# Weighted neighbour aggregation regrouped into wide chunk matmuls, with the partial-sum selection and evacuation done on the vector engine

A Trainium2 kernel in raw Bass, reviewed for correctness before it was run.

## The reference

~~~python
import numpy as np
import jax
import jax.numpy as jnp
def _softmax(x, axis=-1):
    return jax.nn.softmax(x, axis=axis)
def _gelu(x):
    return jax.nn.gelu(x, approximate=True)
def _silu(x):
    return jax.nn.silu(x)
def _sigmoid(x):
    return jax.nn.sigmoid(x)
def _layernorm(x, axis=-1, eps=1e-05):
    m = jnp.mean(x, axis=axis, keepdims=True)
    v = jnp.var(x, axis=axis, keepdims=True)
    return (x - m) / jnp.sqrt(v + eps)
def _scatter_add(tgt, idx, src, axis=0):
    return tgt.at[idx].add(src)
def _segment_sum(src, seg, n):
    return jax.ops.segment_sum(src, seg, n)
kernel_name = 'mk_adj_resnorm_d2_adj_r2_151f9c'
def setup_inputs(seed: int=0):
    np.random.seed(seed)
    _w = jnp.asarray
    def _rec_inputs():
        import jax
        import jax.numpy as jnp
        _gk = jax.random.key(seed)
        x = -0.003407 + 1.001 * jax.random.normal(jax.random.fold_in(_gk, 1), (64, 128, 128), jnp.float32)
        _a = jax.random.bernoulli(jax.random.fold_in(_gk, 2), 0.125, (64, 128, 128))
        _a = jnp.logical_or(_a, jnp.swapaxes(_a, -1, -2))
        _a = jnp.logical_or(_a, jnp.eye(128, dtype=bool))
        _af = _a.astype(jnp.float32)
        _af = _af * jax.random.uniform(jax.random.fold_in(_gk, 3), (64, 128, 128), jnp.float32, 0.05, 1)
        adj = _af
        return (x, adj)
    x, adj = _rec_inputs()
    def _L0_gnn_setup():
        import jax, jax.numpy as jnp
        import numpy as np
        B, S, H, HID = (1, 512, 128, 128)
        LN_EPS = 1e-05
        def _layernorm(y, gamma, beta):
            mu = jnp.mean(y, axis=-1, keepdims=True)
            var = jnp.mean(jnp.square(y - mu), axis=-1, keepdims=True)
            return (y - mu) * jax.lax.rsqrt(var + LN_EPS) * gamma + beta
        key = jax.random.key(seed)
        ks = jax.random.split(key, 8)
        x = jax.random.normal(ks[0], (B, S, H), dtype=jnp.float32)
        adj = jax.random.uniform(ks[1], (B, S, S), dtype=jnp.float32)
        W1 = jax.random.normal(ks[2], (2 * H, HID), dtype=jnp.float32) / np.sqrt(2 * H)
        b1 = jnp.zeros((HID,), dtype=jnp.float32)
        W2 = jax.random.normal(ks[3], (HID, HID), dtype=jnp.float32) / np.sqrt(HID)
        b2 = jnp.zeros((HID,), dtype=jnp.float32)
        gamma = jnp.ones((HID,), dtype=jnp.float32)
        beta = jnp.zeros((HID,), dtype=jnp.float32)
        return {'x': x, 'adj': adj, 'W1': W1, 'b1': b1, 'W2': W2, 'b2': b2, 'gamma': gamma, 'beta': beta}
    _L0_gnn_all = _L0_gnn_setup()
    _L0_gnn_in = {k: v for k, v in _L0_gnn_all.items() if k in ('W1', 'b1', 'W2', 'b2', 'gamma', 'beta')}
    del _L0_gnn_all
    def _L1_gnn_setup():
        import jax, jax.numpy as jnp
        import numpy as np
        C = 128
        key = jax.random.key(seed)
        k_h, k_A, k_Ww, k_Wb, k_aw, k_ab = jax.random.split(key, 6)
        B, N = (8, 1024)
        h = jax.random.normal(k_h, (B, N, C), dtype=jnp.float32)
        A = jax.random.uniform(k_A, (B, N, N), dtype=jnp.float32)
        lim_W = 1.0 / np.sqrt(C)
        W_w = jax.random.uniform(k_Ww, (C, C), minval=-lim_W, maxval=lim_W, dtype=jnp.float32)
        W_b = jax.random.uniform(k_Wb, (C,), minval=-lim_W, maxval=lim_W, dtype=jnp.float32)
        lim_a = 1.0 / np.sqrt(2 * C)
        a_w = jax.random.uniform(k_aw, (2 * C,), minval=-lim_a, maxval=lim_a, dtype=jnp.float32)
        a_b = jax.random.uniform(k_ab, (), minval=-lim_a, maxval=lim_a, dtype=jnp.float32)
        return {'h': h, 'A': A, 'W_w': W_w, 'W_b': W_b, 'a_w': a_w, 'a_b': a_b}
    _L1_gnn_all = _L1_gnn_setup()
    _L1_gnn_in = {k: v for k, v in _L1_gnn_all.items() if k in ('W_w', 'W_b', 'a_w', 'a_b')}
    del _L1_gnn_all
    return {'x': x, 'adj': adj, 'L0_gnn_W1': _L0_gnn_in['W1'], 'L0_gnn_b1': _L0_gnn_in['b1'], 'L0_gnn_W2': _L0_gnn_in['W2'], 'L0_gnn_b2': _L0_gnn_in['b2'], 'L0_gnn_gamma': _L0_gnn_in['gamma'], 'L0_gnn_beta': _L0_gnn_in['beta'], 'L1_gnn_W_w': _L1_gnn_in['W_w'], 'L1_gnn_W_b': _L1_gnn_in['W_b'], 'L1_gnn_a_w': _L1_gnn_in['a_w'], 'L1_gnn_a_b': _L1_gnn_in['a_b']}
def reference(x, adj, L0_gnn_W1, L0_gnn_b1, L0_gnn_W2, L0_gnn_b2, L0_gnn_gamma, L0_gnn_beta, L1_gnn_W_w, L1_gnn_W_b, L1_gnn_a_w, L1_gnn_a_b):
    import jax
    import jax.numpy as jnp
    def _L0_gnn_ref(x, adj, W1, b1, W2, b2, gamma, beta):
        import jax, jax.numpy as jnp
        import numpy as np
        B, S, H, HID = (1, 512, 128, 128)
        LN_EPS = 1e-05
        def _layernorm(y, gamma, beta):
            mu = jnp.mean(y, axis=-1, keepdims=True)
            var = jnp.mean(jnp.square(y - mu), axis=-1, keepdims=True)
            return (y - mu) * jax.lax.rsqrt(var + LN_EPS) * gamma + beta
        hi = jnp.einsum('bsh,hk->bsk', x, W1[:H])
        hj = jnp.einsum('bsh,hk->bsk', x, W1[H:])
        h = jax.nn.relu(hi[:, :, None, :] + hj[:, None, :, :] + b1)
        y = jnp.einsum('bijk,kl->bijl', h, W2) + b2
        y = _layernorm(y, gamma, beta)
        out = jnp.einsum('bij,bijh->bih', adj, y)
        return out
    def _L1_gnn_ref(h, A, W_w, W_b, a_w, a_b):
        import jax, jax.numpy as jnp
        import numpy as np
        C = 128
        Wh = jnp.einsum('bnc,dc->bnd', h, W_w) + W_b
        si = Wh @ a_w[:C]
        sj = Wh @ a_w[C:]
        s = si[:, :, None] + sj[:, None, :] + a_b
        e = jnp.exp(s) * A
        alpha = e / jnp.sum(e, axis=2, keepdims=True)
        h_prime = jnp.einsum('bij,bjc->bic', alpha, h)
        return h_prime
    x = _layernorm(x + _L0_gnn_ref(x, adj, L0_gnn_W1, L0_gnn_b1, L0_gnn_W2, L0_gnn_b2, L0_gnn_gamma, L0_gnn_beta), axis=-1)
    x = _layernorm(x + _L1_gnn_ref(x, adj, L1_gnn_W_w, L1_gnn_W_b, L1_gnn_a_w, L1_gnn_a_b), axis=-1)
    return x
_drawn_inputs = setup_inputs
def setup_inputs(seed=0):
    import zlib
    import numpy as np
    out = dict(_drawn_inputs(seed))
    spreads = {'L0_gnn_b1': (0.0, 0.1),
     'L0_gnn_b2': (0.0, 0.1),
     'L0_gnn_gamma': (1.0, 0.2),
     'L0_gnn_beta': (0.0, 0.1)}
    factors = {'L1_gnn_W_w': 3.976, 'L1_gnn_W_b': 8.0, 'L1_gnn_a_w': 3.81}
    for name, (base, spread) in spreads.items():
        noise = np.random.default_rng([zlib.crc32(name.encode()), seed]).standard_normal(out[name].shape)
        drawn = base * np.exp(spread * noise) if base else spread * noise
        out[name] = jnp.asarray(drawn.astype(out[name].dtype))
    for name, factor in factors.items():
        out[name] = (out[name] * factor).astype(out[name].dtype)
    return out
~~~

## The kernel before

This version passed the check below.

~~~python
from contextlib import ExitStack
from math import sqrt
import concourse.bass as bass
from concourse import mybir
def gnn_pair_kernel(nc, x, adj, W1, b1, W2, b2, gamma, beta, Ww, Wb, aw, ab, out):
    F32 = mybir.dt.float32
    ALU = mybir.AluOpType
    ACT = mybir.ActivationFunctionType
    B, S, H = x.shape
    K = W2.shape[0]
    EPS = 1e-5
    UNIT = 8
    UNITS = S // UNIT
    QUART = 4
    QUARTS = S // QUART
    QPU = UNIT // QUART
    HRING = 4
    YRING = 4
    GROUPS, GROUP = 4, 32
    LAST = S - 1
    PEEL, LOOP_END = 4, B - 2
    CHUNK = 4
    CHUNKS = GROUP // CHUNK
    WEIGHTS_UNIT = 4
    CHUNK_STEP = UNITS // CHUNKS
    EARLY_CHUNKS = (UNITS - WEIGHTS_UNIT) // CHUNK_STEP
    ctx = ExitStack()
    with ctx:
        def sb(name, shape):
            return ctx.enter_context(nc.sbuf_tensor(name, shape, F32))
        def ps(name, shape):
            return ctx.enter_context(nc.psum_tensor(name, shape, F32))
        def sem(name):
            return ctx.enter_context(nc.semaphore(name))
        w1a, w1b = sb("w1a", [H, K]), sb("w1b", [H, K])
        w2, w2T = sb("w2", [K, K]), sb("w2T", [K, K])
        b1c, b2col, gcol = sb("b1c", [K, 1]), sb("b2col", [K, 1]), sb("gcol", [K, 1])
        beta_rows = sb("beta_rows", [S, K])
        ww, wbc = sb("ww", [K, K]), sb("wbc", [K, 1])
        a1c, a2c, abc = sb("a1c", [K, 1]), sb("a2c", [K, 1]), sb("abc", [S, 1])
        ident, ones = sb("ident", [S, S]), sb("ones", [S, S])
        house, centre = sb("house", [K, K]), sb("centre", [K, K])
        basis, basis_half = sb("basis", [K, K]), sb("basis_half", [K, K])
        b2c, b2c_rep = sb("b2c", [K, 1]), sb("b2c_rep", [K, S])
        gdiag = sb("gdiag", [K, K])
        a1rep, a2rep, wbrep, a12 = sb("a1rep", [K, S]), sb("a2rep", [K, S]), sb("wbrep", [K, S]), sb("a12", [K, 1])
        w_pair = sb("w_pair", [K, K])
        w_back = sb("w_back", [K, K])
        v1row, v2row = sb("v1row", [S, K]), sb("v2row", [S, K])
        score_c = sb("score_c", [S, 1])
        bnorm = sb("bnorm", [S, 1])
        epsc = sb("epsc", [S, 1])
        x_in, adj_in = sb("x_in", [S, 2, H]), sb("adj_in", [S, 2, S])
        x_res, adj_res = sb("x_res", [S, 2, H]), sb("adj_res", [S, 2, S])
        adj_sum, x_beta = sb("adj_sum", [S, 1]), sb("x_beta", [S, H])
        sj, si, si_cols, s_terms = sb("sj", [S, 1]), sb("si", [S, 1]), sb("si_cols", [S, S]), sb("s_terms", [S, 2, K])
        xT = sb("xT", [H, S])
        adjT, adjS = sb("adjT", [S, 2, S]), sb("adjS", [S, 2, S])
        aT, bT = sb("aT", [K, 2, S]), sb("bT", [K, 2, S])
        h = sb("h", [K, HRING, UNIT, S])
        y = sb("y", [S, 2, S, K])
        squares = ctx.enter_context(nc.sbuf_tensor("squares", [S, YRING, QUART, K], mybir.dt.bfloat16))
        q = sb("q", [S, 2, S])
        v, sd = sb("v", [S, S]), sb("sd", [S, S])
        rstd = sb("rstd", [S, S])
        wz = sb("wz", [S, S, GROUP])
        o_sb, oT_sb = sb("o_sb", [S, K]), sb("oT_sb", [K, S])
        x1p, x1e = sb("x1p", [S, K]), sb("x1e", [S, K + 1])
        st1, mv1, sd1, rs1 = sb("st1", [S, 6]), sb("mv1", [S, 2]), sb("sd1", [S, 1]), sb("rs1", [S, 1])
        ex, eT = sb("ex", [S, S]), sb("eT", [S, S])
        rz, x2p = sb("rz", [S, 1]), sb("x2p", [S, K])
        st2, mv2, sd2, rs2 = sb("st2", [S, 6]), sb("mv2", [S, 2]), sb("sd2", [S, 1]), sb("rs2", [S, 1])
        x_out = sb("x_out", [S, K])
        y_ps = [ps(f"y_ps{n}", [S, QUART, K]) for n in range(YRING)]
        agg_ps = ps("agg_ps", [S, 512])
        prep_ps = ps("prep_ps", [S, 4, 128])
        tail_ps = ps("tail_ps", [S, 4, 128])
        att_ps = ps("att_ps", [S, 512])
        s_w, s_w1 = sem("weights_loaded"), sem("first_layer_weights_loaded")
        s_const = sem("constants_built")
        s_setup_pe = sem("setup_products")
        s_setup_dve = sem("setup_vector_steps")
        s_ready = sem("setup_done")
        s_two, s_zero = sem("twos_preset"), sem("wz_zeroed")
        x_loaded, adj_loaded, xres_loaded, stored = (
            [sem(f"{n}_{p}") for p in range(2)] for n in ("x_loaded", "adj_loaded", "xres_loaded", "out_stored"))
        xT_ps_s, adjT_ps_s, adjT_sb_s = sem("xT_in_psum"), sem("adjT_in_psum"), sem("adjT_in_sbuf")
        ab_ps_s, ab_sb_s = sem("ab_in_psum"), sem("ab_in_sbuf")
        u_ready, h_ready = sem("preact_ready"), sem("h_ready")
        y_in_psum, y_stored, q_done = sem("y_in_psum"), sem("y_stored"), sem("q_done")
        v_ready, sd_ready, rstd_ready, w_ready = sem("v_ready"), sem("sd_ready"), sem("rstd_ready"), sem("w_ready")
        agg_done, o_stored, oT_ps_s, oT_sb_s, f_ps_s = sem("agg_done"), sem("o_stored"), sem("oT_in_psum"), sem("oT_in_sbuf"), sem("f_in_psum")
        x1p_ready, st1_ready, mv1_ready, sd1_ready, rs1_ready = sem("x1p_ready"), sem("st1_ready"), sem("mv1_ready"), sem("sd1_ready"), sem("rs1_ready")
        x1_ready, score_ps_s = sem("x1_ready"), sem("scores_in_psum")
        ex_ready, eT_ready, att_done = sem("exp_ready"), sem("eT_ready"), sem("attention_in_psum")
        rz_ready, x2p_ready, st2_ready, mv2_ready, sd2_ready, rs2_ready = sem("rz_ready"), sem("x2p_ready"), sem("st2_ready"), sem("mv2_ready"), sem("sd2_ready"), sem("rs2_ready")
        adj_sum_ready, x_beta_ready, sj_ready, si_sum_ready, si_ready = (
            sem(n) for n in ("adj_sum_ready", "x_beta_ready", "sj_ready", "si_sum_ready", "si_ready"))
        s_passed = sem("statistics_wait_passed")
        out_ready = sem("out_ready")
        def run_slots(engine, slot):
            for t in range(PEEL):
                slot(t, t // 2, t % 2, True, True, t >= 1, t >= 2, t >= 3, t)
            with engine.Fori(PEEL // 2, LOOP_END // 2) as pair:
                for p in range(2):
                    slot(pair * 2 + p, pair, p, True, True, True, True, True, PEEL)
            for t in range(LOOP_END, B + 3):
                slot(t, t // 2, t % 2, t < B, t + 1 < B, t <= B, t <= B + 1, True, PEEL)
        def nth16(half, p, off):
            return (half + (p + off) // 2 + 1) * 16
        block = ctx.enter_context(nc.Block())
        @block.sync
        def _(sp):
            for b in range(2):
                sp.dma_start(x_in[:, b, :], x[b]).then_inc(x_loaded[b], 16)
                sp.dma_start(adj_in[:, b, :], adj[b]).then_inc(adj_loaded[b], 16)
                if b == 0:
                    sp.dma_start(w1a[:], W1[0:H, :]).then_inc(s_w1, 16)
                    sp.dma_start(w1b[:], W1[H:2 * H, :]).then_inc(s_w1, 16)
                    sp.dma_start(b1c[:], b1.rearrange("(p o) -> p o", o=1)).then_inc(s_w1, 16)
            def slot(t, half, p, pairs, prep, gather, tail, finish, early):
                if pairs and not (isinstance(t, int) and t + 2 >= B):
                    sp.wait_ge(xT_ps_s, t + 1)
                    sp.dma_start(x_in[:, p, :], x[bass.ds(t + 2, 1)].rearrange("o s h -> (o s) h")).then_inc(x_loaded[p], 16)
                    sp.wait_ge(adjT_ps_s, t + 1)
                    sp.dma_start(adj_in[:, p, :], adj[bass.ds(t + 2, 1)].rearrange("o s h -> (o s) h")).then_inc(adj_loaded[p], 16)
                if gather:
                    if early >= 3:
                        sp.wait_ge(x1p_ready, t - 2)
                    sp.dma_start(x_res[:, 1 - p, :], x[bass.ds(t - 1, 1)].rearrange("o s h -> (o s) h")).then_inc(xres_loaded[1 - p], 16)
                    sp.dma_start(adj_res[:, 1 - p, :], adj[bass.ds(t - 1, 1)].rearrange("o s h -> (o s) h")).then_inc(xres_loaded[1 - p], 16)
                if finish:
                    sp.wait_ge(out_ready, t - 2)
                    sp.dma_start(out[bass.ds(t - 3, 1)].rearrange("o s h -> (o s) h"), x_out[:]).then_inc(stored[1 - p], 16)
            run_slots(sp, slot)
            for p in range(2):
                sp.wait_ge(stored[p], 16 * (B // 2))
        @block.gpsimd
        def _(pool):
            nc.gpsimd.memset(ident[:], 0.0).then_inc(s_const, 1)
            nc.gpsimd.memset(house[:], -1.0 / (K - sqrt(K))).then_inc(s_const, 1)
            nc.gpsimd.memset(ones[:], 1.0).then_inc(s_const, 1)
            pool.wait_ge(s_const, 3)
            nc.gpsimd.affine_select(out=ident[:], in_=ident[:], compare_op=ALU.not_equal, fill=1.0, base=0,
                                    pattern=[[-1, S]], channel_multiplier=1).then_inc(s_const, 1)
            nc.gpsimd.affine_select(out=house[:], in_=house[:], compare_op=ALU.not_equal, fill=1.0 / sqrt(K),
                                    base=-(K - 1), pattern=[[0, K]], channel_multiplier=1).then_inc(s_const, 1)
            nc.gpsimd.memset(epsc[:], EPS).then_inc(s_const, 1)
            def slot(t, half, p, pairs, prep, gather, tail, finish, early):
                if not pairs:
                    return
                for u in range(UNITS):
                    if early == 0 and u == HRING:
                        nc.gpsimd.memset(wz[:], 0.0).then_inc(s_zero, 1)
                    if u == 0:
                        pool.wait_ge(ab_sb_s, t + 1)
                    if not (early == 0 and u < HRING):
                        pool.wait_ge(y_in_psum, t * QUARTS + (u - HRING + 1) * QPU)
                    shape = [K, QPU, GROUPS, S]
                    a_now = aT[:, p, :].rearrange("k (g r) -> k r g", g=GROUPS)[:, u * QPU:(u + 1) * QPU, :]
                    nc.gpsimd.tensor_tensor(
                        h[:, u % HRING].rearrange("k (r g) s -> k r g s", g=GROUPS),
                        bT[:, p, :].unsqueeze(1).unsqueeze(1).broadcast_to(shape),
                        a_now.unsqueeze(3).broadcast_to(shape), ALU.add).then_inc(u_ready, 1)
            run_slots(pool, slot)
        @block.scalar
        def _(act):
            def copy(dst, src):
                return nc.scalar.activation(dst, src, ACT.Copy)
            def prep_copies(b, early):
                act.wait_ge(adjT_ps_s, b + 1)
                if early >= 1:
                    act.wait_ge(ab_ps_s, b)
                copy(xT[:], prep_ps[:, 0, :])
                if early >= 2:
                    act.wait_ge(w_ready, b - 1)
            def relu(t, u):
                act.wait_ge(u_ready, t * UNITS + u + 1)
                nc.scalar.activation(h[:, u % HRING], h[:, u % HRING], ACT.Relu).then_inc(h_ready, 1)
            col = lambda a: a.rearrange("(p o) -> p o", o=1)
            act.dma_start(b2col[:], col(b2)).then_inc(s_w, 16)
            act.dma_start(w2[:], W2[:, :]).then_inc(s_w, 16)
            act.dma_start(gcol[:], col(gamma)).then_inc(s_w, 16)
            act.dma_start(ww[:], Ww[:, :]).then_inc(s_w, 16)
            act.dma_start(wbc[:], col(Wb)).then_inc(s_w, 16)
            act.dma_start(a1c[:], col(aw[0:K])).then_inc(s_w, 16)
            act.dma_start(a2c[:], col(aw[K:2 * K])).then_inc(s_w, 16)
            act.dma_start(abc[:], ab.broadcast_to([S, 1])).then_inc(s_w, 16)
            act.dma_start(beta_rows[:], beta.rearrange("(o k) -> o k", o=1).broadcast_to([S, K])).then_inc(s_w, 16)
            prep_copies(0, 0)
            copy(adjT[:, 0, :], prep_ps[:, 1, :]).then_inc(adjT_sb_s, 1)
            for u in range(2):
                relu(0, u)
            def slot(t, half, p, pairs, prep, gather, tail, finish, early):
                for u in range(UNITS):
                    if gather and u == 2:
                        act.wait_ge(v_ready, t)
                        if early >= 2:
                            act.wait_ge(rstd_ready, t - 1)
                        nc.scalar.activation(sd[:], v[:], ACT.Sqrt, bias=epsc[:, 0:1], scale=1.0 / K).then_inc(sd_ready, 1)
                    if finish and u == 2:
                        act.wait_ge(mv2_ready, t - 2)
                        if early >= 4:
                            act.wait_ge(rs2_ready, t - 3)
                        nc.scalar.activation(sd2[:], mv2[:, 1:2], ACT.Sqrt, bias=epsc[:, 0:1]).then_inc(sd2_ready, 1)
                    if tail and u == 4:
                        act.wait_ge(agg_done, (t - 1) * CHUNKS)
                        if early >= 3:
                            act.wait_ge(oT_ps_s, t - 2)
                        copy(o_sb[:], agg_ps[:, 0:K]).then_inc(o_stored, 1)
                    if tail and u == 6:
                        act.wait_ge(oT_ps_s, t - 1)
                        if early >= 3:
                            act.wait_ge(f_ps_s, t - 2)
                        copy(oT_sb[:], tail_ps[:, 0, :]).then_inc(oT_sb_s, 1)
                    if prep and u == 7:
                        prep_copies(t + 1, early + 1)
                        copy(adjT[:, 1 - p, :], prep_ps[:, 1, :]).then_inc(adjT_sb_s, 1)
                    if tail and u == 9:
                        act.wait_ge(mv1_ready, t - 1)
                        if early >= 3:
                            act.wait_ge(rs1_ready, t - 2)
                        nc.scalar.activation(sd1[:], mv1[:, 1:2], ACT.Sqrt, bias=epsc[:, 0:1]).then_inc(sd1_ready, 1)
                    if tail and u == 14:
                        act.wait_ge(score_ps_s, t - 1)
                        if early >= 3:
                            act.wait_ge(eT_ready, t - 2)
                        act.wait_ge(sj_ready, t - 1)
                        nc.scalar.activation(ex[:], tail_ps[:, 3, :], ACT.Exp, bias=sj[:, 0:1]).then_inc(ex_ready, 1)
                    if pairs:
                        ahead = u + 2
                        if ahead < UNITS:
                            relu(t, ahead)
                        elif prep:
                            relu(t + 1, ahead - UNITS)
                        for k in range(u * QPU, (u + 1) * QPU):
                            if k == 0 and early >= 2:
                                act.wait_ge(agg_done, (t - 2) * CHUNKS + EARLY_CHUNKS)
                            if k == EARLY_CHUNKS * CHUNK and early >= 2:
                                act.wait_ge(agg_done, (t - 1) * CHUNKS)
                            if k == 0 and early == 0:
                                act.wait_ge(s_two, 2)
                            act.wait_ge(y_in_psum, t * QUARTS + k + 1)
                            copy(y[:, p, k * QUART:(k + 1) * QUART, 0:LAST],
                                 y_ps[k % YRING][:, :, 0:LAST]).then_inc(y_stored, 1)
            run_slots(act, slot)
        @block.vector
        def _(dve):
            def project(b, p):
                dve.wait_ge(ab_ps_s, b + 1)
                nc.vector.tensor_copy(aT[:, p, :], prep_ps[:, 2, :])
                nc.vector.tensor_scalar(bT[:, p, :], prep_ps[:, 3, :], b1c[:, 0:1], None, ALU.add).then_inc(ab_sb_s, 1)
            for p in range(2):
                nc.vector.memset(y[:, p, :, LAST:S], 2.0).then_inc(s_two, 1)
            nc.vector.memset(x1e[:], 1.0).then_inc(s_setup_dve, 1)
            dve.wait_ge(s_const, 6)
            nc.vector.tensor_scalar(centre[:], ident[:], -1.0 / K, None, ALU.add).then_inc(s_setup_dve, 1)
            nc.vector.tensor_tensor(basis[:], house[:], ident[:], ALU.add).then_inc(s_setup_dve, 1)
            dve.wait_ge(s_w, 16 * 9)
            nc.vector.tensor_scalar(gdiag[:], ident[:], gcol[:, 0:1], None, ALU.mult).then_inc(s_setup_dve, 1)
            nc.vector.tensor_scalar(a1rep[:], ones[:], a1c[:, 0:1], None, ALU.mult).then_inc(s_setup_dve, 1)
            nc.vector.tensor_scalar(a2rep[:], ones[:], a2c[:, 0:1], None, ALU.mult).then_inc(s_setup_dve, 1)
            nc.vector.tensor_scalar(wbrep[:], ones[:], wbc[:, 0:1], None, ALU.mult).then_inc(s_setup_dve, 1)
            nc.vector.tensor_tensor(a12[:], a1c[:], a2c[:], ALU.add).then_inc(s_setup_dve, 1)
            dve.wait_ge(s_setup_pe, 5)
            dve.wait_ge(s_setup_dve, 8)
            nc.vector.tensor_copy(b2c[:], att_ps[:, 0:1]).then_inc(s_setup_dve, 1)
            nc.vector.tensor_copy(basis[:, LAST:S], att_ps[:, 0:1]).then_inc(s_setup_dve, 1)
            dve.wait_ge(s_setup_dve, 10)
            nc.vector.tensor_scalar(b2c_rep[:], ones[:], b2c[:, 0:1], None, ALU.mult).then_inc(s_setup_dve, 1)
            nc.vector.tensor_copy(basis_half[:, 0:LAST], basis[:, 0:LAST]).then_inc(s_setup_dve, 1)
            nc.vector.tensor_scalar(basis_half[:, LAST:S], basis[:, LAST:S], 0.5, None, ALU.mult).then_inc(s_setup_dve, 1)
            nc.vector.tensor_copy(w2T[:], tail_ps[:, 0, :]).then_inc(s_setup_dve, 1)
            dve.wait_ge(s_w1, 16 * 3)
            project(0, 0)
            nc.vector.tensor_copy(v1row[:], tail_ps[:, 1, :]).then_inc(s_ready, 1)
            nc.vector.tensor_copy(v2row[:], tail_ps[:, 2, :]).then_inc(s_ready, 1)
            nc.vector.tensor_tensor(score_c[:], tail_ps[:, 3, 0:1], abc[:], ALU.add).then_inc(s_ready, 1)
            dve.wait_ge(s_setup_pe, 8)
            nc.vector.tensor_copy(bnorm[:], att_ps[:, 1:2]).then_inc(s_ready, 1)
            nc.vector.tensor_copy(w_pair[:], agg_ps[:, 0:K]).then_inc(s_ready, 1)
            nc.vector.tensor_copy(w_back[:], agg_ps[:, K:2 * K]).then_inc(s_ready, 1)
            dve.wait_ge(s_ready, 6)
            def slot(t, half, p, pairs, prep, gather, tail, finish, early):
                for u in range(UNITS):
                    if gather and u == 0:
                        dve.wait_ge(q_done, t * QUARTS)
                        if early >= 2:
                            dve.wait_ge(sd_ready, t - 1)
                        nc.vector.tensor_scalar(v[:], q[:, 1 - p, :], bnorm[:, 0:1], 0.0, ALU.add, ALU.max).then_inc(v_ready, 1)
                    if finish and u == 0:
                        dve.wait_ge(att_done, t - 2)
                        nc.vector.reciprocal(rz[:], att_ps[:, K:K + 1]).then_inc(rz_ready, 1)
                        dve.wait_ge(rz_ready, t - 2)
                        nc.vector.scalar_tensor_tensor(out=x2p[:], in0=att_ps[:, 0:K], scalar=rz[:, 0:1], in1=x1e[:, 0:K],
                                                       op0=ALU.mult, op1=ALU.add).then_inc(x2p_ready, 1)
                        dve.wait_ge(x2p_ready, t - 2)
                        nc.vector.bn_stats(st2[:], x2p[:]).then_inc(st2_ready, 1)
                        dve.wait_ge(st2_ready, t - 2)
                        dve.sem_inc(s_passed, 1)
                        nc.vector.bn_aggr(mv2[:], st2[:]).then_inc(mv2_ready, 1)
                    if gather and u == 2:
                        dve.wait_ge(sd_ready, t)
                        nc.vector.reciprocal(rstd[:], sd[:]).then_inc(rstd_ready, 1)
                    if finish and u == 2:
                        dve.wait_ge(sd2_ready, t - 2)
                        nc.vector.reciprocal(rs2[:], sd2[:]).then_inc(rs2_ready, 1)
                        dve.wait_ge(rs2_ready, t - 2)
                        if early >= 4:
                            dve.wait_ge(stored[p], nth16(half, p, -4))
                        nc.vector.tensor_scalar(x_out[:], x2p[:], mv2[:, 0:1], rs2[:, 0:1], ALU.subtract, ALU.mult).then_inc(out_ready, 1)
                    if gather and u == 4:
                        dve.wait_ge(adjT_sb_s, t)
                        nc.vector.tensor_copy(adjS[:, 1 - p, :], adjT[:, 1 - p, :])
                        dve.wait_ge(rstd_ready, t)
                        if early >= 2:
                            dve.wait_ge(agg_done, (t - 1) * CHUNKS)
                        else:
                            dve.wait_ge(s_zero, 1)
                        diag = wz[:].rearrange("j (g r) c -> j g (r c)", g=GROUPS)[:, :, 0:GROUP * GROUP:GROUP + 1]
                        nc.vector.tensor_tensor(diag, adjT[:, 1 - p, :].rearrange("j (g r) -> j g r", g=GROUPS),
                                                rstd[:].rearrange("j (r g) -> j g r", g=GROUPS), ALU.mult).then_inc(w_ready, 1)
                    if tail and u == 7:
                        dve.wait_ge(xres_loaded[p], nth16(half, p, -2) * 2)
                        nc.vector.reduce_sum(adj_sum[:], adj_res[:, p, :], axis=mybir.AxisListType.X).then_inc(adj_sum_ready, 1)
                        dve.wait_ge(adj_sum_ready, t - 1)
                        nc.vector.scalar_tensor_tensor(out=x_beta[:], in0=beta_rows[:], scalar=adj_sum[:, 0:1], in1=x_res[:, p, :],
                                                       op0=ALU.mult, op1=ALU.add).then_inc(x_beta_ready, 1)
                        dve.wait_ge(x_beta_ready, t - 1)
                        dve.wait_ge(f_ps_s, t - 1)
                        nc.vector.tensor_tensor(x1p[:], tail_ps[:, 1, :], x_beta[:], ALU.add).then_inc(x1p_ready, 1)
                        dve.wait_ge(x1p_ready, t - 1)
                        nc.vector.bn_stats(st1[:], x1p[:]).then_inc(st1_ready, 1)
                        dve.wait_ge(st1_ready, t - 1)
                        dve.sem_inc(s_passed, 1)
                        nc.vector.bn_aggr(mv1[:], st1[:]).then_inc(mv1_ready, 1)
                    if tail and u == 9:
                        dve.wait_ge(sd1_ready, t - 1)
                        nc.vector.reciprocal(rs1[:], sd1[:]).then_inc(rs1_ready, 1)
                        dve.wait_ge(rs1_ready, t - 1)
                        nc.vector.tensor_scalar(x1e[:, 0:K], x1p[:], mv1[:, 0:1], rs1[:, 0:1], ALU.subtract, ALU.mult).then_inc(x1_ready, 1)
                        dve.wait_ge(x1_ready, t - 1)
                        if early >= 3:
                            dve.wait_ge(ex_ready, t - 2)
                        nc.vector.tensor_tensor_reduce(out=s_terms[:, 0, :], in0=x1e[:, 0:K], in1=v2row[:], scale=1.0, scalar=score_c[:, 0:1],
                                                       op0=ALU.mult, op1=ALU.add, accum_out=sj[:, 0:1]).then_inc(sj_ready, 1)
                        nc.vector.tensor_tensor_reduce(out=s_terms[:, 1, :], in0=x1e[:, 0:K], in1=v1row[:], scale=1.0, scalar=0.0,
                                                       op0=ALU.mult, op1=ALU.add, accum_out=si[:, 0:1]).then_inc(si_sum_ready, 1)
                        dve.wait_ge(si_sum_ready, t - 1)
                        nc.vector.tensor_scalar(si_cols[:], ones[:], si[:, 0:1], None, ALU.mult).then_inc(si_ready, 1)
                    if prep and u == 10:
                        if early >= 1:
                            dve.wait_ge(u_ready, t * UNITS)
                        project(t + 1, 1 - p)
                    if tail and u == 14:
                        dve.wait_ge(ex_ready, t - 1)
                        nc.vector.tensor_tensor(eT[:], ex[:], adjS[:, p, :], ALU.mult).then_inc(eT_ready, 1)
                    if pairs:
                        for k in range(u * QPU, (u + 1) * QPU):
                            dve.wait_ge(y_stored, t * QUARTS + k + 1)
                            for n in range(QUART):
                                i = k * QUART + n
                                last = nc.vector.tensor_tensor_reduce(
                                    out=squares[:, k % YRING, n, :], in0=y_ps[k % YRING][:, n, :], in1=y[:, p, i, :],
                                    scale=1.0, scalar=0.0, op0=ALU.mult, op1=ALU.add, accum_out=q[:, p, i:i + 1])
                            last.then_inc(q_done, 1)
            run_slots(dve, slot)
        @block.tensor
        def _(pe):
            def mm(dst, lhsT, rhs, start=True, stop=True):
                return nc.tensor.matmul(dst, lhsT, rhs, start=start, stop=stop)
            def prep_transposes(b, p, loads, later):
                pe.wait_ge(x_loaded[p], loads)
                if later:
                    pe.wait_ge(ab_sb_s, b)
                nc.tensor.transpose(prep_ps[:, 0, :], x_in[:, p, :], ident[:]).then_inc(xT_ps_s, 1)
                pe.wait_ge(adj_loaded[p], loads)
                nc.tensor.transpose(prep_ps[:, 1, :], adj_in[:, p, :], ident[:]).then_inc(adjT_ps_s, 1)
            def prep_products(b):
                pe.wait_ge(adjT_sb_s, b + 1)
                mm(prep_ps[:, 2, :], w1a[:], xT[:])
                mm(prep_ps[:, 3, :], w1b[:], xT[:]).then_inc(ab_ps_s, 1)
            pe.wait_ge(s_const, 6)
            prep_transposes(0, 0, 16, False)
            pe.wait_ge(s_w, 16 * 9)
            pe.wait_ge(s_setup_dve, 8)
            mm(att_ps[:, 0:1], centre[:], b2col[:]).then_inc(s_setup_pe, 1)
            nc.tensor.transpose(tail_ps[:, 0, :], w2[:], ident[:]).then_inc(s_setup_pe, 1)
            mm(tail_ps[:, 1, :], a1rep[:], ww[:]).then_inc(s_setup_pe, 1)
            mm(tail_ps[:, 2, :], a2rep[:], ww[:]).then_inc(s_setup_pe, 1)
            mm(tail_ps[:, 3, 0:1], wbrep[:], a12[:]).then_inc(s_setup_pe, 1)
            pe.wait_ge(s_w1, 16 * 3)
            prep_products(0)
            pe.wait_ge(s_setup_dve, 14)
            mm(att_ps[:, 1:2], b2c_rep[:], b2c[:]).then_inc(s_setup_pe, 1)
            mm(agg_ps[:, 0:K], w2T[:], basis[:]).then_inc(s_setup_pe, 1)
            mm(agg_ps[:, K:2 * K], basis_half[:], gdiag[:]).then_inc(s_setup_pe, 1)
            pe.wait_ge(s_ready, 6)
            def weighted_sums(b_parity, chunk):
                for r in range(chunk * CHUNK, (chunk + 1) * CHUNK):
                    for g in range(GROUPS):
                        last = nc.tensor.matmul(agg_ps[g * GROUP:(g + 1) * GROUP, 0:K], wz[:, g * GROUP + r, :],
                                                y[:, b_parity, r * GROUPS + g, :],
                                                start=(r == 0), stop=(r == GROUP - 1), tile_position=(0, g * GROUP))
                last.then_inc(agg_done, 1)
            def slot(t, half, p, pairs, prep, gather, tail, finish, early):
                for u in range(UNITS):
                    if finish and u == 0:
                        pe.wait_ge(eT_ready, t - 2)
                        mm(att_ps[:, 0:K + 1], eT[:], x1e[:]).then_inc(att_done, 1)
                    if tail and u == 5:
                        pe.wait_ge(o_stored, t - 1)
                        nc.tensor.transpose(tail_ps[:, 0, :], o_sb[:], ident[:]).then_inc(oT_ps_s, 1)
                    if prep and u == 6:
                        prep_transposes(t + 1, 1 - p, nth16(half, p, 1), True)
                    if tail and u == 7:
                        pe.wait_ge(oT_sb_s, t - 1)
                        mm(tail_ps[:, 1, :], oT_sb[:], w_back[:]).then_inc(f_ps_s, 1)
                    if prep and u == 8:
                        prep_products(t + 1)
                    if tail and u == 12:
                        pe.wait_ge(si_ready, t - 1)
                        nc.tensor.transpose(tail_ps[:, 3, :], si_cols[:], ident[:]).then_inc(score_ps_s, 1)
                    if pairs:
                        pe.wait_ge(h_ready, t * UNITS + u + 1)
                        for k in range(u * QPU, (u + 1) * QPU):
                            if not (early == 0 and k < YRING):
                                pe.wait_ge(q_done, t * QUARTS + k - YRING + 1)
                            for n in range(QUART):
                                last = mm(y_ps[k % YRING][:, n, :], h[:, u % HRING, (k % QPU) * QUART + n, :], w_pair[:])
                            last.then_inc(y_in_psum, 1)
                    chunk = (u + 1 - WEIGHTS_UNIT) // CHUNK_STEP - 1
                    chunk_due = (u + 1 - WEIGHTS_UNIT) % CHUNK_STEP == 0
                    if gather and chunk_due and chunk >= 0:
                        if chunk == 0:
                            pe.wait_ge(w_ready, t)
                            if early >= 2:
                                pe.wait_ge(o_stored, t - 1)
                        weighted_sums(1 - p, chunk)
                    if tail and chunk_due and chunk < 0:
                        weighted_sums(p, chunk + CHUNKS)
            run_slots(pe, slot)
_INS = ["x", "adj", "L0_gnn_W1", "L0_gnn_b1", "L0_gnn_W2", "L0_gnn_b2", "L0_gnn_gamma", "L0_gnn_beta",
        "L1_gnn_W_w", "L1_gnn_W_b", "L1_gnn_a_w", "L1_gnn_a_b"]
def kernel(**inputs):
    import numpy as _np
    import concourse.bacc as _bacc
    from concourse import mybir as _mybir
    from concourse.bass_utils import run_bass_kernel_spmd as _run
    nc = _bacc.Bacc("TRN2", target_bir_lowering=False, num_devices=1)
    arrays, args = {}, []
    for name in _INS:
        a = _np.ascontiguousarray(inputs[name])
        if a.ndim == 0:
            a = a.reshape(1, 1)
        arrays[f"in_{name}_dram"] = a
        args.append(nc.dram_tensor(f"in_{name}_dram", a.shape, _mybir.dt.from_np(a.dtype), kind="ExternalInput").ap())
    out = nc.dram_tensor("out_dram", inputs["x"].shape, _mybir.dt.float32, kind="ExternalOutput").ap()
    gnn_pair_kernel(nc, *args, out)
    r = _run(nc, [arrays], core_ids=[0])
    return r.results[0]["out_dram"]
~~~

## The change

The aggregation step used 16 narrow matmuls per chunk, each with a mostly zero 32-column stationary block. The new version issues one 512-column matmul per row group and chunk, so four pairs' rows stream through one stationary block, and `wz` shrinks from 4096 to 1024 elements per partition. Each output row then holds four candidate 128-column blocks. The vector engine keeps the right one with a 0/1 mask `part`, which replaces the scalar engine's copy into `o_sb`.

~~~diff
--- before.py
+++ after.py
@@ -62,9 +62,10 @@
         squares = ctx.enter_context(nc.sbuf_tensor("squares", [S, YRING, QUART, K], mybir.dt.bfloat16))
         q = sb("q", [S, 2, S])
         v, sd = sb("v", [S, S]), sb("sd", [S, S])
         rstd = sb("rstd", [S, S])
-        wz = sb("wz", [S, S, GROUP])
+        wz = sb("wz", [S, GROUPS, CHUNKS, GROUP])
+        part = sb("part", [S, CHUNK])
         o_sb, oT_sb = sb("o_sb", [S, K]), sb("oT_sb", [K, S])
         x1p, x1e = sb("x1p", [S, K]), sb("x1e", [S, K + 1])
         st1, mv1, sd1, rs1 = sb("st1", [S, 6]), sb("mv1", [S, 2]), sb("sd1", [S, 1]), sb("rs1", [S, 1])
         ex, eT = sb("ex", [S, S]), sb("eT", [S, S])
@@ -88,9 +89,9 @@
         ab_ps_s, ab_sb_s = sem("ab_in_psum"), sem("ab_in_sbuf")
         u_ready, h_ready = sem("preact_ready"), sem("h_ready")
         y_in_psum, y_stored, q_done = sem("y_in_psum"), sem("y_stored"), sem("q_done")
         v_ready, sd_ready, rstd_ready, w_ready = sem("v_ready"), sem("sd_ready"), sem("rstd_ready"), sem("w_ready")
-        agg_done, o_stored, oT_ps_s, oT_sb_s, f_ps_s = sem("agg_done"), sem("o_stored"), sem("oT_in_psum"), sem("oT_in_sbuf"), sem("f_in_psum")
+        agg_done, o_part, o_stored, oT_ps_s, oT_sb_s, f_ps_s = sem("agg_done"), sem("o_part"), sem("o_stored"), sem("oT_in_psum"), sem("oT_in_sbuf"), sem("f_in_psum")
         x1p_ready, st1_ready, mv1_ready, sd1_ready, rs1_ready = sem("x1p_ready"), sem("st1_ready"), sem("mv1_ready"), sem("sd1_ready"), sem("rs1_ready")
         x1_ready, score_ps_s = sem("x1_ready"), sem("scores_in_psum")
         ex_ready, eT_ready, att_done = sem("exp_ready"), sem("eT_ready"), sem("attention_in_psum")
         rz_ready, x2p_ready, st2_ready, mv2_ready, sd2_ready, rs2_ready = sem("rz_ready"), sem("x2p_ready"), sem("st2_ready"), sem("mv2_ready"), sem("sd2_ready"), sem("rs2_ready")
@@ -202,13 +203,8 @@
                         act.wait_ge(mv2_ready, t - 2)
                         if early >= 4:
                             act.wait_ge(rs2_ready, t - 3)
                         nc.scalar.activation(sd2[:], mv2[:, 1:2], ACT.Sqrt, bias=epsc[:, 0:1]).then_inc(sd2_ready, 1)
-                    if tail and u == 4:
-                        act.wait_ge(agg_done, (t - 1) * CHUNKS)
-                        if early >= 3:
-                            act.wait_ge(oT_ps_s, t - 2)
-                        copy(o_sb[:], agg_ps[:, 0:K]).then_inc(o_stored, 1)
                     if tail and u == 6:
                         act.wait_ge(oT_ps_s, t - 1)
                         if early >= 3:
                             act.wait_ge(f_ps_s, t - 2)
@@ -253,8 +249,9 @@
             for p in range(2):
                 nc.vector.memset(y[:, p, :, LAST:S], 2.0).then_inc(s_two, 1)
             nc.vector.memset(x1e[:], 1.0).then_inc(s_setup_dve, 1)
             dve.wait_ge(s_const, 6)
+            nc.vector.reduce_sum(part[:], ident[:].rearrange("p (c s) -> p s c", s=CHUNK), axis=mybir.AxisListType.X).then_inc(s_two, 1)
             nc.vector.tensor_scalar(centre[:], ident[:], -1.0 / K, None, ALU.add).then_inc(s_setup_dve, 1)
             nc.vector.tensor_tensor(basis[:], house[:], ident[:], ALU.add).then_inc(s_setup_dve, 1)
             dve.wait_ge(s_w, 16 * 9)
             nc.vector.tensor_scalar(gdiag[:], ident[:], gcol[:, 0:1], None, ALU.mult).then_inc(s_setup_dve, 1)
@@ -308,19 +305,31 @@
                         dve.wait_ge(rs2_ready, t - 2)
                         if early >= 4:
                             dve.wait_ge(stored[p], nth16(half, p, -4))
                         nc.vector.tensor_scalar(x_out[:], x2p[:], mv2[:, 0:1], rs2[:, 0:1], ALU.subtract, ALU.mult).then_inc(out_ready, 1)
+                    if tail and u == 3:
+                        dve.wait_ge(agg_done, (t - 1) * CHUNKS)
+                        if early >= 3:
+                            dve.wait_ge(oT_ps_s, t - 2)
+                        nc.vector.tensor_scalar(o_sb[:], agg_ps[:, 0:K], part[:, 0:1], None, ALU.mult).then_inc(o_part, 1)
+                        for c in range(1, CHUNK):
+                            dve.wait_ge(o_part, (t - 2) * (CHUNK - 1) + c)
+                            nc.vector.scalar_tensor_tensor(out=o_sb[:], in0=agg_ps[:, c * K:(c + 1) * K], scalar=part[:, c:c + 1],
+                                                           in1=o_sb[:], op0=ALU.mult, op1=ALU.add).then_inc(
+                                                               o_stored if c == CHUNK - 1 else o_part, 1)
                     if gather and u == 4:
                         dve.wait_ge(adjT_sb_s, t)
                         nc.vector.tensor_copy(adjS[:, 1 - p, :], adjT[:, 1 - p, :])
                         dve.wait_ge(rstd_ready, t)
                         if early >= 2:
                             dve.wait_ge(agg_done, (t - 1) * CHUNKS)
                         else:
                             dve.wait_ge(s_zero, 1)
-                        diag = wz[:].rearrange("j (g r) c -> j g (r c)", g=GROUPS)[:, :, 0:GROUP * GROUP:GROUP + 1]
-                        nc.vector.tensor_tensor(diag, adjT[:, 1 - p, :].rearrange("j (g r) -> j g r", g=GROUPS),
-                                                rstd[:].rearrange("j (r g) -> j g r", g=GROUPS), ALU.mult).then_inc(w_ready, 1)
+                        flat = wz[:]
+                        columns = bass.AP(flat.tensor, flat.offset,
+                                          [list(flat.ap[0]), [CHUNKS * GROUP, GROUPS], [GROUP + CHUNK, CHUNKS], [1, CHUNK]])
+                        nc.vector.tensor_tensor(columns, adjT[:, 1 - p, :].rearrange("j (g c s) -> j g c s", g=GROUPS, s=CHUNK),
+                                                rstd[:].rearrange("j (c s g) -> j g c s", g=GROUPS, s=CHUNK), ALU.mult).then_inc(w_ready, 1)
                     if tail and u == 7:
                         dve.wait_ge(xres_loaded[p], nth16(half, p, -2) * 2)
                         nc.vector.reduce_sum(adj_sum[:], adj_res[:, p, :], axis=mybir.AxisListType.X).then_inc(adj_sum_ready, 1)
                         dve.wait_ge(adj_sum_ready, t - 1)
@@ -396,13 +405,13 @@
             mm(agg_ps[:, 0:K], w2T[:], basis[:]).then_inc(s_setup_pe, 1)
             mm(agg_ps[:, K:2 * K], basis_half[:], gdiag[:]).then_inc(s_setup_pe, 1)
             pe.wait_ge(s_ready, 6)
             def weighted_sums(b_parity, chunk):
-                for r in range(chunk * CHUNK, (chunk + 1) * CHUNK):
-                    for g in range(GROUPS):
-                        last = nc.tensor.matmul(agg_ps[g * GROUP:(g + 1) * GROUP, 0:K], wz[:, g * GROUP + r, :],
-                                                y[:, b_parity, r * GROUPS + g, :],
-                                                start=(r == 0), stop=(r == GROUP - 1), tile_position=(0, g * GROUP))
+                y_chunk = y[:, b_parity, chunk * CHUNK * GROUPS:(chunk + 1) * CHUNK * GROUPS, :].rearrange(
+                    "j (r g) m -> j r g m", g=GROUPS)
+                for g in range(GROUPS):
+                    last = nc.tensor.matmul(agg_ps[g * GROUP:(g + 1) * GROUP, :], wz[:, g, chunk, :], y_chunk[:, :, g, :],
+                                            start=(chunk == 0), stop=(chunk == CHUNKS - 1), tile_position=(0, g * GROUP))
                 last.then_inc(agg_done, 1)
             def slot(t, half, p, pairs, prep, gather, tail, finish, early):
                 for u in range(UNITS):
                     if finish and u == 0:
~~~

## The check

The check is the build for the chip, then a run in the instruction-level simulator with its race detector on. The run must end, and the outputs must be finite and agree with the reference within bounds. The ways it can end:

A. it passes
B. a data race: two accesses to the same memory (SBUF, PSUM or DRAM) that nothing orders, a PSUM bank conflict among them
C. a semaphore race: a wait that different increments can meet, or an increment or clear that is not ordered with a wait and can change what the wait sees
D. deadlock or hang: instructions wait on each other for ever, whether the build finds the cycle, the simulator stops, or the run times out
E. NaN or inf turns up in an output or on the way
F. wrong values: finite, but they differ from the reference by more than the check allows
G. a read of memory that was never written or still holds another tile's data, or an access out of bounds
H. the build refuses the kernel: no space, an operand or instruction that the hardware rules do not allow, or a check of the builder such as low-precision accumulation
I. the chip stops the program with an error

## The review, before the run

**Layout of `wz`.** The hand-built `columns` pattern addresses `g*256 + c*36 + s`, which is `wz[j, g, c, 4c+s]`. Its largest offset is 768+252+3 = 1023, inside the 1024-element row. `adjT` is read at `32g+4c+s`. `rstd` is read at `(4c+s)*4+g`, the same `r*GROUPS+g` order that `y` uses. All three patterns have shape [128,4,8,4], so three free dimensions; the existing GpSimd `tensor_tensor` already uses that many.

**Matmul.** `y_chunk[:, :, g, :]` holds rows `(4*chunk+r)*4+g`. Output row m of group g is non-zero only in chunk m//4, and its wanted block is m%4. `part[p, s]` sums `ident[p, 4c+s]` over c, so it is 1 exactly when p%4 == s. Since 32 is a multiple of 4, this also holds across groups. Unwanted blocks are finite sums multiplied by 0, so the selection loses nothing.

**PSUM.** The output is 512 fp32, exactly the one bank of `agg_ps`. Each 32-partition quadrant has one accumulation group, with `start=(chunk == 0)` covering all 512 columns. That matches the zero-region rule on the Trainium skill's PSUM page, and nothing unwritten is read. `scalar_tensor_tensor` has one PSUM input; `o_sb` and `part` are in SBUF.

**`agg_ps` reuse.** PE writes chunk 0 of batch t-1 only after `pe.wait_ge(o_stored, t - 1)`. That count now comes from the last of the four DVE reads. DVE reads only after `dve.wait_ge(agg_done, (t - 1) * CHUNKS)`, when all 8 chunks of batch t-2 are finished. At t=1 the earlier users of the bank are the setup copies, covered by `s_ready` 6.

**`o_part` counts.** Each tail adds three: the `tensor_scalar`, c=1 and c=2. The waits are 3(t-2)+1, +2 and +3. At t=2 these are 1, 2, 3, and at t=3 they are 4, 5, 6. The c=3 step increments `o_stored` once. Each in-place read of `o_sb` therefore follows its previous write. Overwriting `o_sb` waits for `oT_ps_s` t-2, the previous transpose.

**`s_two` now reaches 3.** ACT still waits for 2. All three increments come from DVE in order, with the two memsets first, so 2 still means both memsets are done. `part` has no dedicated wait. The later `dve.wait_ge(s_setup_dve, 8)` needs increments from subsequent DVE instructions, which puts `part` before any tail. The kernel already relies on this in-order cover, for example for `aT` before `ab_sb_s`.

**Orderings lost by moving the copy off ACT.** The `o_stored` increment from ACT used to imply that ACT's earlier `Exp` read of `tail_ps[:, 3, :]` was done before PE's next transpose into that bank. DVE at u=14 of slot t-1 waits for `ex_ready` t-2, so the DVE increment implies the same. The `y` overwrites keep their own `agg_done` waits, and `adjT` reuse keeps `w_ready`.

**Deadlock.** DVE stops at u=3 for chunk 7, which PE issues at its own u=3. PE needs at most `q_done` 32t+4 there, meaning quarters 0 to 3, which DVE finished in u=0 and u=1. The needed relus come from ACT at u=1. PE needs `o_stored` only at u=5. The drain slot t=B+1 still runs chunks 6 and 7, then the evacuation, then the transpose.

**`wz` reuse.** The first write waits on `s_zero`; later writes wait on the previous batch's `agg_done`. Off-pattern zeros are never overwritten.

**`y` chunk ranges.** Chunk c still reads rows 16c to 16c+15, so `EARLY_CHUNKS * CHUNK` = 24 quarters remains the right boundary for ACT.

**Least trusted place.** The `weighted_sums` matmul pairs a two-free-dimension moving operand [4,128] with a flat 512-column output. The element counts agree and 512 is the allowed maximum, but a strict shape check in the builder would refuse it. The positional `bass.AP(...)` call carries a smaller risk of the same kind.

Chances: A 86%, B 3%, C 2%, D 2%, E 1%, F 2%, G 1%, H 3%, I 0%.

Forecast: A.

## The result

The version passed the check.

## Which parts matter

Each of these was run through the same check:

- the change without its part at lines 312 to 312 (from `if gather and u == 4:`) of the kernel before: deadlocked ("DeadlockException: Deadlock detected! / simulate(): machine quiescent with 32 timeline(s) still parked — deadlock: /   core 0 I-2137: parked on SemWait { wait: SyncWait { sync_type: semaphore, id: 124, ant_name: Some("y_stored"), wait_mode: sem_ge_imm, wait_value: Some(75), wait_reg: None }, receive_overhead_ns: 7 }")
- the change without its part at lines 320 to 404 (from `diag = wz[:].rearrange("j (g r) c -> j g (r c)", g=GROUPS)[:, :, 0:GRO`) of the kernel before: was refused by the build ("ValueError: Input dims and shape must have the same length. input_dims = [["j"], ["g", "r"], ["c"]], input_shape = [128, 4, 8, 32] /   line 243, in gnn_pair_kernel: @block.vector /   line 374, in _: run_slots(dve, slot)")

## Why

**The vector engine is the only source of `o_stored`.** The ACT copy into `o_sb` is gone. The new block `if tail and u == 3:` replaces it, and its last step picks `o_stored if c == CHUNK - 1 else o_part`.

The run with that block left out deadlocked on `y_stored`, wait value 75. Only the vector engine waits on that semaphore, with `dve.wait_ge(y_stored, t * QUARTS + k + 1)`. With QUARTS = 32, 75 = 2*32 + 10 + 1, so t = 2 and k = 10, the first quarter of u = 5.

In code order, PE at t = 2, u = 5 meets `pe.wait_ge(o_stored, t - 1)`, which asks for 1, before its matmuls for k = 10. Without the block nothing ever raises `o_stored`. So `y_in_psum` stays at 74, ACT's wait for 75 at k = 10 cannot pass, and the vector engine's `y_stored` wait after it cannot either. The printed value matches this chain. In the full version the block sits at u = 3, ahead of PE's u = 5.

**The block's own wait can be met.** It waits for `agg_done` at `(t - 1) * CHUNKS`. PE issues chunk 7 of that batch at u = 3, after its pairs k = 6 and 7, which need at most `q_done` 32t + 4. The vector engine finishes those four quarters in u = 0 and u = 1. Had the block been put at the end of slot t-1, it would have waited for chunk 7 too, which PE issues only in slot t after products that need `q_done` from slot t (not run).

**Bank reuse in `agg_ps`.** The output now fills all 512 columns. PE's next chunk 0 comes after `pe.wait_ge(o_stored, t - 1)`, and that increment is on the fourth and last read of the bank. If it had been on the first read, PE's transpose of `o_sb` at u = 5 could have met the three later `o_sb` steps (not run).

**Accumulation.** Each group g writes its own 32-partition quadrant with `start=(chunk == 0)`. That start covers the whole output, so every column is written before it is read. `start=True` on every chunk would have lost the earlier chunks' rows (not run).

**Selection.** `columns` reaches offset g*256 + c*36 + s, which is `wz[j, g, c, 4c+s]`; the largest is 1023 of 1024. Output row 32g + 4c + s therefore has its right value in column block s. `part[p, s]` is 1 exactly where p % 4 == s. A step of `GROUP` instead of `GROUP + CHUNK` would have put every chunk's weights into rows 0 to 3 of its group (not run). The other blocks are finite, so the zero mask removes them.

**In-place sums.** `o_part` rises by 3 per tail, and the waits are 3(t-2) + 1, + 2 and + 3. A factor of `CHUNK` instead of `CHUNK - 1` would ask for 5 at t = 3 when only 4 had been posted, and the vector engine would stop there (not run).

**What the evidence does not settle.** The second run put back the old `diag` and narrow matmuls against the new four-dimensional `wz`, and the build refused the old rearrange. It shows that the old `diag` view cannot stand over the new `wz`; the build stopped in the vector block, before the old matmuls, and it says nothing about the new pattern's values. For those, only the full pass speaks. No run isolates `part`, the `o_part` counts or the third `s_two` increment.

## On a chip

The Trainium skill's page on VectorE says that a same-engine read after write between two consecutive vector instructions was measured stale on silicon without a semaphore: the `o_sb` steps have one, while `part` relies on the waits for later vector instructions in setup, such as `dve.wait_ge(s_setup_dve, 8)`. By the code that cover looks sufficient, but no chip run is shown. The chip's fp32 rounding over the wide matmuls and the speed of the new form are also open; no run shown measures them.

## The review in hindsight

The forecast was right. The deciding step was the account of `o_stored`: it followed the increment to "the last of the four DVE reads", tied PE's chunk 0 to it, and then checked that the vector engine's stop at u = 3 can end, with the figure `q_done` 32t+4. The run without that block confirms how much hangs on it, since by the code PE's u = 5 wait is where the stop begins.

The paragraph on orderings lost by moving the copy off ACT was also worth the effort. It found that the old ACT increment covered the `Exp` read of `tail_ps[:, 3, :]`, and that the vector engine's u = 14 wait on `ex_ready` covers it now.

The place named as least trusted, the two-free-dimension moving operand against a flat 512-column output, was accepted by the build, and so was the positional `bass.AP(...)`. No real flaw stands out.

## What to carry to other kernels

When the step that signals a buffer moves to another engine, count the new increments against every old wait, and place the new wait in code order against the work that meets it: the run without the new block deadlocked, and by the code one missing increment stops PE, ACT and the vector engine. Also list what the old engine's increment implied about its earlier reads, and find the wait that now covers each. When a buffer changes its dimensions, check every view of it in the same step; the second run was refused on one old rearrange.
